# A change to a kernel

A Trainium2 kernel in raw Bass. Each change is traced through the code before it is run; then its result is given, and at the end why.

## The inputs

From the reference program:

~~~python
kernel_name = 'mk_adj_resnorm_d1_adj_r2_044b35'
_drawn_inputs = setup_inputs
def setup_inputs(seed: int=0):
    np.random.seed(seed)
    _w = jnp.asarray
    def _rec_inputs():
        import jax
        import jax.numpy as jnp
        _gk = jax.random.key(seed)
        x = -0.0005207 + 1.001 * jax.random.normal(jax.random.fold_in(_gk, 1), (4096, 128), jnp.float32)
        _a = jax.random.bernoulli(jax.random.fold_in(_gk, 2), 0.00390625, (4096, 4096))
        adj = _a.astype(jnp.int32)
        return (x, adj)
    x, adj = _rec_inputs()
    def _L0_gnn_setup():
        import jax, jax.numpy as jnp
        import numpy as np
        N = 4096
        IN_F = 128
        OUT_F = 128
        ALPHA = 0.2
        NEG_INF = -1000000000000.0
        def _xavier(key, shape, gain=1.414):
            fan_in, fan_out = (shape[0], shape[1])
            bound = gain * np.sqrt(6.0 / (fan_in + fan_out))
            return jax.random.uniform(key, shape, jnp.float32, -bound, bound)
        key = jax.random.key(seed)
        k1, k2, k3, k4 = jax.random.split(key, 4)
        inp = jax.random.normal(k1, (N, IN_F), jnp.float32)
        adj = jax.random.randint(k2, (N, N), 0, 2, jnp.int32)
        W = _xavier(k3, (IN_F, OUT_F))
        a = _xavier(k4, (2 * OUT_F, 1))
        return {'inp': inp, 'adj': adj, 'W': W, 'a': a}
    _L0_gnn_all = _L0_gnn_setup()
    _L0_gnn_in = {k: v for k, v in _L0_gnn_all.items() if k in ('W', 'a')}
    del _L0_gnn_all
    return {'x': x, 'adj': adj, 'L0_gnn_W': _L0_gnn_in['W'], 'L0_gnn_a': _L0_gnn_in['a']}
def setup_inputs(seed=0):
    import zlib
    import numpy as np
    out = dict(_drawn_inputs(seed))
    spreads = {}
    factors = {}
    for name, (base, spread) in spreads.items():
        noise = np.random.default_rng([zlib.crc32(name.encode()), seed]).standard_normal(out[name].shape)
        drawn = base * np.exp(spread * noise) if base else spread * noise
        out[name] = jnp.asarray(drawn.astype(out[name].dtype))
    for name, factor in factors.items():
        out[name] = (out[name] * factor).astype(out[name].dtype)
    return out
~~~

## The kernel

This version passes the check below. Parts that the changes do not touch are left out, as marked.

~~~python
from contextlib import ExitStack
import numpy as np
import concourse.bass as bass
from concourse import mybir
F32 = mybir.dt.float32
BF16 = mybir.dt.bfloat16
I32 = mybir.dt.int32
ALU = mybir.AluOpType
ACT = mybir.ActivationFunctionType
AX = mybir.AxisListType
P = 128
N = 4096
TILES = 8
ROWS = TILES * P
HALF = ROWS // 2
CHUNKS = N // ROWS
STEPS = N // P
PAIR = 2
UNITS = STEPS // PAIR
ADJ_RING = 4
BODY = ADJ_RING
TURNS = UNITS // BODY
MASK_RING = BODY
P_RING = PAIR * BODY
TAIL = (range(0, 2), range(2, 4), range(4, 6), range(6, 7), range(7, 8))
GROUPS = len(TAIL)
GROUPED = 8
LAST_SLOT = P + 2
TINY = float(np.finfo(np.float32).tiny)
WARMING = 7
TOTALS_AT = 7
EXP_AT = 1
RESIDUAL_AT, MOMENTS_AT, RESULT_AT = 3, 4, 6
CUT_AT, TURN_AT, TURNED_AT = 1, 2, 7
YW = P + 1
HW = P + 2
YS = 132
BANK = 512
SLOT = 256
ALPHA = 0.2
LIFT = 60.0
CUT = float(np.exp(np.float64(LIFT + 1.0)))
OPEN = 1.0e27
EPS = 1e-5
FIRST = 2 * P
PIECES = ((0, FIRST), (FIRST, ROWS), (ROWS, 2 * ROWS), (2 * ROWS, 3 * ROWS), (3 * ROWS, 4 * ROWS))
R_PIECES = (slice(0, FIRST), slice(ROWS - FIRST, ROWS), slice(FIRST, ROWS - FIRST))
Y_GROUP = 4
def gat_layer(nc, x_rows, x_cols, packed, adj, out, r_dram):
    with ExitStack() as ctx:
        def sb(name, shape, dt=F32):
            return ctx.enter_context(nc.sbuf_tensor(name, shape, dt))
        def sem(name):
            return ctx.enter_context(nc.semaphore(name))
        xT = sb("xT", [P, N])
# ... lines 56 to 82 left out
        p_ring = sb("p_ring", [P, P_RING, ROWS])
# ... lines 84 to 86 left out
        scale = sb("scale", [P, TILES])
# ... lines 88 to 91 left out
        resid = sb("resid", [P, ROWS])
        stats = sb("stats", [P, TILES, 6])
        moments = sb("moments", [P, TILES, 2])
        eps_col = sb("eps_col", [P, 1])
        var_eps = sb("var_eps", [P, TILES])
        power = sb("power", [P, TILES])
        rstd = sb("rstd", [P, TILES])
        res = sb("res", [P, 2, ROWS])
        floored = sb("floored", [P, TILES])
        open_h = sb("open_h", [P, ROWS])
        mean_exp = sb("mean_exp", [P, P])
        mean_part = sb("mean_part", [P, P])
        lonely = sb("lonely", [P, P])
        ps = ctx.enter_context(nc.psum_tensor("ps", [P, 8 * BANK], F32))
        def acc(chunk):
            half = (chunk % 2) * 4 * BANK
            return ps[:, half:half + 4 * BANK].rearrange("p (n c) -> p n c", c=SLOT)
        def sums(c, tiles):
            if c == CHUNKS - 1 and tiles[0] in (0, TILES - 1):
                bank = ps[:, 4 * BANK:4 * BANK + 3 * LAST_SLOT].rearrange("p (n c) -> p n c", c=LAST_SLOT)
                return bank[:, 0:2] if tiles[0] == 0 else bank[:, 2:3]
            return acc(c)[:, tiles[0]:tiles[-1] + 1]
        def sums_of(c, n):
            if c == CHUNKS - 1 and n in (0, 1):
                return sums(c, TAIL[0])[:, n]
            return sums(c, range(n, n + 1))[:, 0]
        y3 = y[:, :].rearrange("p (t c) -> p t c", c=YS)
        f = y3[:, :, P]
        wa_ps = ps[:, BANK:BANK + 2]
        max_ps = ps[:, BANK:BANK + P]
        s1_ps = (ps[:, 3 * BANK:3 * BANK + FIRST], ps[:, 2 * BANK:2 * BANK + FIRST], ps[:, BANK:2 * BANK])
        r_turned_ps = ps[0:STEPS, 4 * BANK:4 * BANK + P]
        hsum_ps = ps[:, 5 * BANK:5 * BANK + P]
        warm_ps = ps[:, 0:BANK]
        w_landed = sem("w_landed")
# ... lines 127 to 130 left out
        stored = [sem("stored0"), sem("stored1")]
# ... lines 132 to 164 left out
        mask_ready = sem("mask_ready")
        p_ready = sem("p_ready")
        piece_ready = sem("piece_ready")
        p_used = sem("p_used")
# ... lines 169 to 177 left out
        stats_ready = sem("stats_ready")
        moments_ready = sem("moments_ready")
        var_ready = sem("var_ready")
        rstd_ready = sem("rstd_ready")
        res_ready = sem("res_ready")
        last_res_ready = sem("last_res_ready")
        mean_exp_ready = sem("mean_exp_ready")
        mean_part_ready = sem("mean_part_ready")
        mean_low_ready = sem("mean_low_ready")
        lonely_ready = sem("lonely_ready")
        floor_ready = sem("floor_ready")
        last_scale_ready = sem("last_scale_ready")
        last_empty_found = sem("last_empty_found")
        last_open_ready = sem("last_open_ready")
        last_exp_ready = sem("last_exp_ready")
        last_x_ready = sem("last_x_ready")
        last_part_ready = sem("last_part_ready")
        last_resid_ready = sem("last_resid_ready")
        last_stats_ready = sem("last_stats_ready")
        last_moments_ready = sem("last_moments_ready")
        last_var_ready = sem("last_var_ready")
        last_rstd_ready = sem("last_rstd_ready")
        block = ctx.enter_context(nc.Block())
        @block.sync
        def _(sp):
            for i, (lo, hi) in enumerate(PIECES):
                sp.dma_start(xT[:, lo:hi], x_cols[:, lo:hi]).then_inc(xT_landed[i], 16)
            for k in range(PAIR):
                sp.dma_start(adj_ring[:, 0, k], adj[0][:, k]).then_inc(first_adj[k], 16)
            for s in range(1, ADJ_RING):
                sp.dma_start(adj_ring[:, s], adj[s]).then_inc(adj_landed[s], 16)
            with sp.Fori(1, CHUNKS * TURNS) as turn:
                for s in range(BODY):
                    sp.wait_ge(mask_ready, turn * BODY + (s - ADJ_RING + 1))
                    sp.dma_start(adj_ring[:, s], adj[bass.ds(turn * BODY + s, 1)].rearrange("u p k i -> p (u k) i")
                                 ).then_inc(adj_landed[s], 16)
            for g in range(GROUPS):
                cols = slice(TAIL[g][0] * P, (TAIL[g][-1] + 1) * P)
                sp.wait_ge(last_res_ready, g + 1)
                sp.dma_start(out[CHUNKS - 1][:, cols], res[:, (CHUNKS - 1) % 2, cols]).then_inc(last_stored, 16)
            sp.wait_ge(last_stored, 16 * GROUPS)
        @block.gpsimd
        def _(pool):
            pool.wait_ge(xsum_done, CHUNKS)
            nc.gpsimd.tensor_tensor(x_pair[:], x_part[:, 0:2], x_part[:, 2:4], ALU.add).then_inc(xsum_added, 1)
            pool.wait_ge(xsum_added, 1)
            nc.gpsimd.tensor_tensor(x_sum[:], x_pair[:, 0:1], x_pair[:, 1:2], ALU.add).then_inc(xsum_added, 1)
            pool.wait_ge(xsum_added, 2)
            pool.wait_ge(consts_set, 1)
            nc.gpsimd.tensor_scalar(x_sum_wide[:], ones_sq[:], x_sum[:], None, ALU.mult).then_inc(xsum_spread, 1)
            def make_y(tiles):
                nc.gpsimd.tensor_tensor(y3[:, tiles, 0:P], y3[:, tiles, 0:P],
                                        f[:, tiles].unsqueeze(2).broadcast_to([P, tiles.stop - tiles.start, P]), ALU.mult
                                        ).then_inc(y_ready, 1)
            pool.wait_ge(qf_ready, 2)
            pool.wait_ge(h_copied[0], 1)
            make_y(slice(0, 2))
            make_y(slice(2, Y_GROUP))
            pool.wait_ge(r_rows_ready, 1)
            pool.dma_start(r_dram, r_turned_sb[:]).then_inc(r_stored, 16)
            pool.wait_ge(r_stored, 16)
            r_line = r_dram.rearrange("t p -> (t p)").unsqueeze(0)
            pool.dma_start(r[:, ROWS:N], r_line[:, ROWS:N].broadcast_to([P, N - ROWS])).then_inc(r_landed, 16)
            for c in range(2):
                pool.dma_start(x_sb[:, c], x_rows[c]).then_inc(x_landed[c], 16)
            def rows_of(tensor, tiles):
                return tensor[:, tiles[0] * P:(tiles[-1] + 1) * P]
            def new_h(g, before, tiles):
                t = slice(tiles[0], tiles[-1] + 1)
                pool.wait_ge(scale_ready, g + 1)
                pool.wait_ge(num_ready, g + 1)
                if before:
                    pool.wait_ge(resid_ready, before)
                nc.gpsimd.tensor_tensor(rows_of(h_new, tiles).rearrange("p (n c) -> p n c", c=P),
                                        rows_of(num, tiles).rearrange("p (n c) -> p n c", c=P),
                                        scale[:, t].unsqueeze(2).broadcast_to([P, len(tiles), P]), ALU.mult
                                        ).then_inc(h_new_ready, 1)
            def inverse_deviation(g, before, tiles):
                t = slice(tiles[0], tiles[-1] + 1)
                pool.wait_ge(moments_ready, g + 1)
                nc.gpsimd.tensor_scalar(var_eps[:, t], moments[:, t, 1], EPS, None, ALU.add).then_inc(var_ready, 1)
                pool.wait_ge(var_ready, g + 1)
                if before:
                    pool.wait_ge(res_ready, before)
                nc.gpsimd.tensor_tensor(rstd[:, t], var_eps[:, t], power[:, t], ALU.pow).then_inc(rstd_ready, 1)
            for c in range(CHUNKS - 1):
                new_h(c, c, range(TILES))
                pool.wait_ge(part_ready, c + 1)
                if c + 2 < CHUNKS:
                    pool.dma_start(x_sb[:, c % 2], x_rows[c + 2]).then_inc(x_landed[c % 2], 16)
                inverse_deviation(c, c, range(TILES))
                pool.wait_ge(res_ready, c + 1)
                pool.dma_start(out[c], res[:, c % 2]).then_inc(stored[c % 2], 16)
            for g in range(GROUPS):
                t = slice(TAIL[g][0], TAIL[g][-1] + 1)
                pool.wait_ge(last_var_ready, g + 1)
                if g == 0:
                    pool.wait_ge(res_ready, CHUNKS - 1)
                nc.gpsimd.tensor_tensor(rstd[:, t], var_eps[:, t], power[:, t], ALU.pow).then_inc(last_rstd_ready, 1)
            pool.wait_ge(stored[0], 32)
            pool.wait_ge(stored[1], 16)
        @block.scalar
        def _(act):
            act.dma_start(weights[:], packed).then_inc(w_landed, 16)
            act.wait_ge(consts_set, 1)
            nc.scalar.activation(table_junk[:], eps_col[:], ACT.Exp)
            def sum_of_x(c):
                if c == 0:
                    act.wait_ge(xT_landed[0], 16)
                act.wait_ge(xT_landed[c + 1], 16)
                if c >= 1:
                    act.wait_ge(xsum_done, c)
                nc.scalar.activation(x_copy[:], xT[:, c * ROWS:(c + 1) * ROWS], ACT.Identity, accum_out=x_part[:, c:c + 1]
                                     ).then_inc(xsum_done, 1)
            def copy_h(c):
                act.wait_ge(h_summed, c + 1)
                act.wait_ge(scores_copied, c + 1)
                nc.scalar.copy(y3[:, c * TILES:(c + 1) * TILES, 0:P], acc(c)[:, :, 0:P]).then_inc(h_copied[1], 1)
            sum_of_x(0)
            sum_of_x(1)
# ... lines 298 to 301 left out
            def first_rows(piece):
                act.wait_ge(s1_summed, piece + 1)
                nc.scalar.activation(r[:, R_PIECES[piece]], s1_ps[piece], ACT.Exp, bias=q_bias[:], scale=-(1.0 - ALPHA)
                                     ).then_inc(r_raw, 1)
            act.wait_ge(bias_ready, 1)
            first_rows(0)
            act.wait_ge(scores_copied, CHUNKS)
            nc.scalar.activation(q[:], s2, ACT.Exp, bias=q_bias[:], scale=1.0 - ALPHA).then_inc(qf_ready, 1)
            act.wait_ge(bias_ready, 2)
            nc.scalar.activation(f, s2, ACT.Exp, bias=f_bias[:], scale=ALPHA).then_inc(qf_ready, 1)
            first_rows(1)
            first_rows(2)
            def mask(s, landed):
                act.wait_ge(adj_landed[s], landed)
                nc.scalar.activation(mask_ring[:, s], adj_ring[:, s], ACT.Relu, scale=OPEN).then_inc(mask_ready, 1)
            def scale_y(t, column):
                return nc.scalar.activation(y3[:, t, 0:P], y3[:, t, 0:P], ACT.Copy, scale=column)
            def first_y(group):
                act.wait_ge(qf_ready, 2)
                act.wait_ge(h_copied[0], group // 4 + 1)
                act.wait_ge(h_copied[1], 2)
                for t in range(group * Y_GROUP, (group + 1) * Y_GROUP):
                    u = scale_y(t, y3[:, t, P:P + 1])
                u.then_inc(y_scaled, 1)
            def exp_of_h(g, before, tiles):
                cols = slice(tiles[0] * P, (tiles[-1] + 1) * P)
                act.wait_ge(h_new_ready, g + 1)
                if before:
                    act.wait_ge(part_ready, before)
                nc.scalar.activation(exp_h[:, cols], h_new[:, cols], ACT.Exp).then_inc(exp_ready, 1)
            for k in range(PAIR):
                act.wait_ge(adj_landed[1], 16)
                if k == 1:
                    act.wait_ge(first_mask, PAIR)
                m = nc.scalar.activation(mask_ring[:, 1, k], adj_ring[:, 1, k], ACT.Relu, scale=OPEN)
                if k == 0:
                    m.then_inc(second_mask, 1)
                else:
                    m.then_inc(mask_ready, 2)
            first_y(1)
            mask(2, 16)
            first_y(2)
            mask(3, 16)
            first_y(3)
            act.wait_ge(scores_copied, CHUNKS)
            nc.scalar.activation(r_cols[:], s1, ACT.Exp, bias=q_bias[:], scale=-(1.0 - ALPHA)).then_inc(r_cols_raw, 1)
            def adj_count(turn, s):
                return turn * 16 if s == 0 else turn * 16 + 16
            def turn_of_masks(turn, exp_of=None, y_groups=()):
                for s in range(BODY):
                    act.wait_ge(p_ready, turn * (PAIR * BODY) + PAIR * (s - MASK_RING + 1))
                    mask(s, adj_count(turn, s))
                    if exp_of is not None and s == EXP_AT:
                        exp_of_h(exp_of, exp_of, range(TILES))
                    if s in y_groups:
                        first_y(y_groups[s])
# ... lines 358 to 360 left out
            for c in range(1, CHUNKS):
                turn_of_masks(c * TURNS)
                turn_of_masks(c * TURNS + 1, c - 1)
                with act.Fori(c * TURNS + 2, (c + 1) * TURNS) as turn:
                    turn_of_masks(turn)
            act.wait_ge(hsum_copied, 1)
            nc.scalar.activation(mean_exp[:], h_sum[:], ACT.Exp, scale=1.0 / N).then_inc(mean_exp_ready, 1)
            c = CHUNKS - 1
            for g in range(GROUPS):
                cols = slice(TAIL[g][0] * P, (TAIL[g][-1] + 1) * P)
                act.wait_ge(floor_ready, g + 1)
                nc.scalar.activation(open_h[:, cols].rearrange("p (n c) -> p n c", c=P), sums(c, TAIL[g])[:, :, 0:P], ACT.Relu
                                     ).then_inc(last_open_ready, 1)
                act.wait_ge(last_scale_ready, g + 1)
                act.wait_ge(part_ready, CHUNKS - 1)
                for n in TAIL[g]:
                    e = nc.scalar.activation(exp_h[:, n * P:(n + 1) * P], sums_of(c, n)[:, 0:P], ACT.Exp, scale=scale[:, n:n + 1])
                e.then_inc(last_exp_ready, 1)
        @block.vector
        def _(dve):
            nc.vector.memset(warm[:], 0.0).then_inc(warm_set, 1)
            nc.vector.memset(power[:], -0.5)
            nc.vector.memset(ones_sq[:], 1.0)
            nc.vector.memset(eps_col[:], EPS).then_inc(consts_set, 1)
            dve.wait_ge(wa_summed, 1)
            nc.vector.tensor_copy(w_ext[:, P:HW], wa_ps).then_inc(wa_set, 1)
            dve.wait_ge(wa_set, 1)
            dve.wait_ge(consts_set, 1)
            nc.vector.tensor_scalar(wa1_wide[:], ones_sq[:], w_ext[:, P + 1:HW], None, ALU.mult).then_inc(wa1_spread, 1)
            def copy_scores(c):
                dve.wait_ge(h_summed, c + 1)
                nc.vector.tensor_copy(scores[:, c * TILES:(c + 1) * TILES, :], acc(c)[:, :, P:HW]).then_inc(scores_copied, 1)
            def copy_h(c):
                nc.vector.tensor_copy(y3[:, c * TILES:(c + 1) * TILES, 0:P], acc(c)[:, :, 0:P]).then_inc(h_copied[0], 1)
            copy_scores(0)
            copy_h(0)
# ... lines 397 to 399 left out
            dve.wait_ge(scores_copied, CHUNKS - 1)
            nc.vector.reduce_max(part_max[:, 0:1], s2[:, 0:STEPS - TILES], AX.X).then_inc(part_max_done, 1)
            dve.wait_ge(part_max_done, 1)
            nc.vector.tensor_scalar(peak[:], ident, part_max[:, 0:1], None, ALU.mult).then_inc(peak_set, 1)
            dve.wait_ge(h_summed, CHUNKS)
            nc.vector.reduce_max(part_max[:, 1:2], acc(CHUNKS - 1)[:, :, P], AX.X).then_inc(part_max_done, 1)
            dve.wait_ge(peak_set, 1)
            dve.wait_ge(part_max_done, 2)
# ... lines 408 to 412 left out
            dve.wait_ge(top_found, 1)
            nc.vector.tensor_scalar(q_bias[:], top[:], -(1.0 - ALPHA), LIFT, ALU.mult, ALU.add).then_inc(bias_ready, 1)
            nc.vector.tensor_scalar(f_bias[:], top[:], -ALPHA, None, ALU.mult).then_inc(bias_ready, 1)
            def first_mask_of(k):
                dve.wait_ge(first_adj[k], 16)
                nc.vector.tensor_scalar(mask_ring[:, 0, k], adj_ring[:, 0, k], OPEN, 0.0, ALU.mult, ALU.max).then_inc(first_mask, 1)
            def weigh(rows, k, q_col):
                m = mask_ring[:, (k // PAIR) % MASK_RING, k % PAIR]
                nc.vector.scalar_tensor_tensor(p_ring[:, k % P_RING], rows, q_col, m, ALU.max, ALU.min).then_inc(p_ready, 1)
            first_mask_of(0)
            for piece, cols in enumerate(R_PIECES):
                dve.wait_ge(r_raw, piece + 1)
                nc.vector.tensor_scalar(r[:, cols], r[:, cols], CUT, None, ALU.min).then_inc(r_ready, 1)
                if piece == 0:
                    dve.wait_ge(qf_ready, 1)
# ... lines 428 to 430 left out
                nc.vector.scalar_tensor_tensor(p_ring[:, 0, cols], r[:, cols], q[:, 0:1], mask_ring[:, 0, 0, cols],
                                               ALU.max, ALU.min).then_inc(p_ready if last else piece_ready, 1)
            first_mask_of(1)
            def totals(c, g, before, tiles):
                a = acc(c)
                t = slice(tiles[0], tiles[-1] + 1)
                nc.vector.tensor_scalar(empty[:, t], a[:, t, P], 0.0, None, ALU.is_equal).then_inc(empty_found, 1)
                dve.wait_ge(empty_found, g + 1)
                nc.vector.scalar_tensor_tensor(total[:, t], empty[:, t], float(N), a[:, t, P], ALU.mult, ALU.add
# ... lines 440 to 443 left out
                for n in tiles:
                    if n == tiles[1]:
                        dve.wait_ge(total_done, g + 1)
                        nc.vector.reciprocal(scale[:, t], total[:, t]).then_inc(scale_ready, 1)
                    u = nc.vector.scalar_tensor_tensor(num[:, n * P:(n + 1) * P], h_sum[:], empty[:, n:n + 1], a[:, n, 0:P],
                                                       ALU.mult, ALU.add)
                u.then_inc(num_ready, 1)
            def residual(g, c, tiles):
                cols = slice(tiles[0] * P, (tiles[-1] + 1) * P)
                dve.wait_ge(exp_ready, g + 1)
                dve.wait_ge(x_landed[c % 2], 16 * (c // 2 + 1))
                nc.vector.scalar_tensor_tensor(part_sum[:, cols], exp_h[:, cols], 1.0, x_sb[:, c % 2, cols], ALU.min, ALU.add
                                               ).then_inc(part_ready, 1)
                dve.wait_ge(part_ready, g + 1)
                nc.vector.scalar_tensor_tensor(resid[:, cols], h_new[:, cols], 0.0, part_sum[:, cols], ALU.max, ALU.add
                                               ).then_inc(resid_ready, 1)
            def row_moments(g, tiles):
                dve.wait_ge(resid_ready, g + 1)
                for n in tiles:
                    u = nc.vector.bn_stats(stats[:, n], resid[:, n * P:(n + 1) * P])
                u.then_inc(stats_ready, 1)
                dve.wait_ge(stats_ready, g + 1)
                for n in tiles:
                    u = nc.vector.bn_aggr(moments[:, n], stats[:, n])
                u.then_inc(moments_ready, 1)
            def normalise(c, tiles):
                for n in tiles:
                    cols = slice(n * P, (n + 1) * P)
                    u = nc.vector.tensor_scalar(res[:, c % 2, cols], resid[:, cols], moments[:, n, 0:1], rstd[:, n:n + 1],
                                                ALU.subtract, ALU.mult)
                return u
            for c in range(CHUNKS):
# ... lines 476 to 478 left out
                for k in range(PAIR * BODY):
# ... lines 480 to 486 left out
                    elif step == PAIR + 1:
                        dve.wait_ge(mask_ready, 2)
                    elif step % PAIR == 0:
                        dve.wait_ge(mask_ready, step // PAIR + 1)
                    if step >= P_RING:
                        dve.wait_ge(p_used, step - P_RING + 1)
                    weigh(rows, k, q[:, k:k + 1])
                    if c >= 1 and k == TOTALS_AT:
                        dve.wait_ge(p_used, c * STEPS)
                        totals(c - 1, c - 1, c - 1, range(TILES))
                def turn_of_steps(turn, between):
                    for k in range(PAIR * BODY):
                        if k % PAIR == 0:
                            dve.wait_ge(mask_ready, turn * BODY + (c * UNITS + k // PAIR + 1))
                        dve.wait_ge(p_used, turn * (PAIR * BODY) + (c * STEPS + k - P_RING + 1))
                        weigh(rows, k, q[:, bass.ds(turn * (PAIR * BODY) + k, 1)])
                        if between:
                            between(k)
                def last_stages(k):
                    if k == RESIDUAL_AT:
                        residual(c - 1, c - 1, range(TILES))
                    if k == MOMENTS_AT:
                        row_moments(c - 1, range(TILES))
                    if k == RESULT_AT:
                        dve.wait_ge(rstd_ready, c)
                        if c - 1 >= 2:
                            dve.wait_ge(stored[(c - 1) % 2], 16 * ((c - 1) // 2))
                        normalise(c - 1, range(TILES)).then_inc(res_ready, 1)
                def turn_rows(k):
                    if k == CUT_AT:
                        dve.wait_ge(r_cols_raw, 1)
                        nc.vector.tensor_scalar(r_cols[:], r_cols[:], CUT, None, ALU.min).then_inc(r_cols_cut, 1)
                    if k == TURNED_AT:
                        dve.wait_ge(r_turned, 1)
                        nc.vector.tensor_copy(r_turned_sb[:], r_turned_ps).then_inc(r_rows_ready, 1)
                turn_of_steps(1, last_stages if c >= 1 else turn_rows)
                with dve.Fori(2, TURNS) as turn:
                    turn_of_steps(turn, None)
                if c == 0:
                    dve.wait_ge(hsum_summed, 1)
                    nc.vector.tensor_copy(h_sum[:], hsum_ps).then_inc(hsum_copied, 1)
            c = CHUNKS - 1
            dve.wait_ge(mean_exp_ready, 1)
            nc.vector.tensor_scalar(mean_part[:], h_sum[:], 1.0 / N, 0.0, ALU.mult, ALU.max).then_inc(mean_part_ready, 1)
            nc.vector.tensor_scalar(mean_exp[:], mean_exp[:], 1.0, 1.0, ALU.min, ALU.subtract).then_inc(mean_low_ready, 1)
            dve.wait_ge(mean_part_ready, 1)
            dve.wait_ge(mean_low_ready, 1)
            nc.vector.tensor_tensor(lonely[:], mean_part[:], mean_exp[:], ALU.add).then_inc(lonely_ready, 1)
            dve.wait_ge(lonely_ready, 1)
            dve.wait_ge(x_landed[c % 2], 16 * (c // 2 + 1))
            def last_totals(g):
                t = slice(TAIL[g][0], TAIL[g][-1] + 1)
                dve.wait_ge(last_sums, g + 1)
                if g == 0:
                    dve.wait_ge(h_new_ready, c)
                nc.vector.tensor_scalar(floored[:, t], sums(c, TAIL[g])[:, :, P], TINY, None, ALU.max).then_inc(floor_ready, 1)
                dve.wait_ge(floor_ready, g + 1)
                nc.vector.reciprocal(scale[:, t], floored[:, t]).then_inc(last_scale_ready, 1)
                nc.vector.tensor_scalar(empty[:, t], floored[:, t], TINY, None, ALU.is_equal).then_inc(last_empty_found, 1)
            def last_rows(g):
                dve.wait_ge(last_empty_found, g + 1)
                for n in TAIL[g]:
                    cols = slice(n * P, (n + 1) * P)
                    u = nc.vector.scalar_tensor_tensor(num[:, cols], lonely[:], empty[:, n:n + 1], x_sb[:, c % 2, cols],
                                                       ALU.mult, ALU.add)
                u.then_inc(last_x_ready, 1)
                cols = slice(TAIL[g][0] * P, (TAIL[g][-1] + 1) * P)
                dve.wait_ge(last_exp_ready, g + 1)
                dve.wait_ge(last_x_ready, g + 1)
                nc.vector.scalar_tensor_tensor(part_sum[:, cols], exp_h[:, cols], 1.0, num[:, cols], ALU.min, ALU.add
                                               ).then_inc(last_part_ready, 1)
                dve.wait_ge(last_part_ready, g + 1)
                dve.wait_ge(last_open_ready, g + 1)
                for n in TAIL[g]:
                    cols = slice(n * P, (n + 1) * P)
                    u = nc.vector.scalar_tensor_tensor(resid[:, cols], open_h[:, cols], scale[:, n:n + 1], part_sum[:, cols],
                                                       ALU.mult, ALU.add)
                u.then_inc(last_resid_ready, 1)
            def last_moments(g):
                t = slice(TAIL[g][0], TAIL[g][-1] + 1)
                dve.wait_ge(last_resid_ready, g + 1)
                for n in TAIL[g]:
                    u = nc.vector.bn_stats(stats[:, n], resid[:, n * P:(n + 1) * P])
                u.then_inc(last_stats_ready, 1)
                dve.wait_ge(last_stats_ready, g + 1)
                for n in TAIL[g]:
                    u = nc.vector.bn_aggr(moments[:, n], stats[:, n])
                u.then_inc(last_moments_ready, 1)
                dve.wait_ge(last_moments_ready, g + 1)
                nc.vector.tensor_scalar(var_eps[:, t], moments[:, t, 1], EPS, None, ALU.add).then_inc(last_var_ready, 1)
            for g in range(GROUPS + 1):
                if g < GROUPS:
                    last_totals(g)
                    last_rows(g)
                    last_moments(g)
                if g >= 1:
                    dve.wait_ge(last_rstd_ready, g)
                    if g == 1:
                        dve.wait_ge(stored[c % 2], 16)
                    normalise(c, TAIL[g - 1]).then_inc(last_res_ready, 1)
        @block.tensor
        def _(pe):
            pe.wait_ge(warm_set, 1)
            for _ in range(WARMING):
                nc.tensor.matmul(warm_ps, warm[:, 0:P], warm[:], start=True, stop=True)
            pe.wait_ge(w_landed, 16)
            nc.tensor.matmul(wa_ps, wT, a_sb, start=True, stop=True).then_inc(wa_summed, 1)
            for _ in range(2):
                nc.tensor.matmul(warm_ps, warm[:, 0:P], warm[:], start=True, stop=True)
# ... lines 596 to 613 left out
            def sum_rows(piece):
                lo, hi = R_PIECES[piece].start, R_PIECES[piece].stop
                for at in range(lo, hi, FIRST):
                    m = nc.tensor.matmul(s1_ps[piece][:, at - lo:at - lo + FIRST], wa1_wide[:], xT[:, at:at + FIRST],
                                         start=True, stop=True)
                m.then_inc(s1_summed, 1)
            sum_rows(0)
            pe.wait_ge(consts_set, 1)
            pe.wait_ge(peak_set, 2)
            nc.tensor.matmul(max_ps, ones_sq[:], peak[:], start=True, stop=True).then_inc(max_spread, 1)
            sum_rows(1)
            pe.wait_ge(top_found, 1)
            sum_rows(2)
            def add_up(c, k, tiles, y_tile, first):
                for n in tiles:
                    m = nc.tensor.matmul(sums_of(c, n)[:, 0:YW], p_ring[:, k % P_RING, n * P:(n + 1) * P], y_tile,
                                         start=(first and n % 2 == 0), stop=True, skip_group_check=True)
                return m
            for c in range(CHUNKS):
                if c == 1:
                    pe.wait_ge(hsum_copied, 1)
                if c >= 2:
                    pe.wait_ge(num_ready, c - 1)
                for k in range(PAIR * BODY):
                    tiles = range(TILES)
                    if c == 0 and k == 0:
# ... lines 640 to 647 left out
                    if c == 0 and k == Y_GROUP:
                        pe.wait_ge(y_scaled, 1)
                    pe.wait_ge(p_ready, c * STEPS + k + 1)
                    add_up(c, k, tiles, y3[:, k, 0:YW], k == 0).then_inc(p_used, 1)
                if c == 0:
                    for k in range(PAIR * BODY, 2 * PAIR * BODY):
                        if k % Y_GROUP == 0:
                            pe.wait_ge(y_scaled, k // Y_GROUP)
                        pe.wait_ge(p_ready, k + 1)
                        add_up(c, k, range(TILES), y3[:, k, 0:YW], False).then_inc(p_used, 1)
                        if k == PAIR * BODY + TURN_AT:
                            pe.wait_ge(r_cols_cut, 1)
                            pe.wait_ge(h_copied[1], 2)
                            pe.wait_ge(scores_copied, CHUNKS)
                            nc.tensor.transpose(r_turned_ps, r_cols[:], ident).then_inc(r_turned, 1)
                            pe.wait_ge(xsum_spread, 1)
                            nc.tensor.matmul(hsum_ps, x_sum_wide[:], w_ext[:, 0:P], start=True, stop=True
                                             ).then_inc(hsum_summed, 1)
                turns = TURNS - 1 if c == CHUNKS - 1 else TURNS
                with pe.Fori(2 if c == 0 else 1, turns) as turn:
                    for k in range(PAIR * BODY):
                        if c == 0 and k % Y_GROUP == 0:
                            pe.wait_ge(y_scaled, turn * (PAIR * BODY // Y_GROUP) + k // Y_GROUP)
                        pe.wait_ge(p_ready, turn * (PAIR * BODY) + (c * STEPS + k + 1))
                        add_up(c, k, range(TILES), y[:, bass.ds(turn * (PAIR * BODY * YS) + k * YS, YW)], False
                               ).then_inc(p_used, 1)
            c = CHUNKS - 1
            for k in range(STEPS - PAIR * BODY, STEPS - GROUPED):
                pe.wait_ge(p_ready, c * STEPS + k + 1)
                add_up(c, k, range(TILES), y3[:, k, 0:YW], False).then_inc(p_used, 1)
            for g in range(GROUPS):
                if TAIL[g][0] == TILES - 1:
                    pe.wait_ge(last_exp_ready, 1)
                for k in range(STEPS - GROUPED, STEPS):
                    if g == 0:
                        pe.wait_ge(p_ready, c * STEPS + k + 1)
                    m = add_up(c, k, TAIL[g], y3[:, k, 0:YW], False)
                m.then_inc(last_sums, 1)
def kernel(x, adj, L0_gnn_W, L0_gnn_a):
# ... lines 687 to 698 left out
    aps = [nc.dram_tensor(n, list(v.shape), mybir.dt.from_np(v.dtype), kind="ExternalInput").ap() for n, v in arrays.items()]
    out = nc.dram_tensor("out", [CHUNKS, P, ROWS], F32, kind="ExternalOutput").ap()
    r_dram = nc.dram_tensor("r_dram", [STEPS, P], F32, kind="Internal").ap()
# ... lines 702 to 705 left out
~~~

## The check

Each version is built for the chip and then run in the instruction-level simulator with its race detector on. The run must end, and the outputs must be finite and agree with the reference within bounds. A version can fail by a data race, a semaphore race, a deadlock, NaN or inf, wrong values, a read of memory that it has not written, or a refusal by the build. The simulator fills memory that was never written with NaN and refuses most reads of bytes that still belong to an earlier tile.

## Change 1, to the kernel above

~~~diff
--- before.py
+++ after.py
@@ -22,10 +22,12 @@
 TURNS = UNITS // BODY
 MASK_RING = BODY
 P_RING = PAIR * BODY
-TAIL = (range(0, 2), range(2, 4), range(4, 6), range(6, 7), range(7, 8))
+TAIL = (range(0, 3), range(3, 4), range(4, 5), range(5, 6), range(6, 7), range(7, 8))
 GROUPS = len(TAIL)
-GROUPED = 8
+LATE = 4
+GROUPED = P_RING + LATE
 LAST_SLOT = P + 2
+LAST_HOME = ((4, 0), (4, 1), (4, 2), (5, 0), (6, 0), (5, 1), (6, 1), (7, 0))
 TINY = float(np.finfo(np.float32).tiny)
 WARMING = 7
 TOTALS_AT = 7
@@ -102,19 +104,23 @@
         mean_exp = sb("mean_exp", [P, P])
         mean_part = sb("mean_part", [P, P])
         lonely = sb("lonely", [P, P])
+        minus_mean = sb("minus_mean", [P, TILES])
+        shift = sb("shift", [P, TILES])
         ps = ctx.enter_context(nc.psum_tensor("ps", [P, 8 * BANK], F32))
         def acc(chunk):
             half = (chunk % 2) * 4 * BANK
             return ps[:, half:half + 4 * BANK].rearrange("p (n c) -> p n c", c=SLOT)
-        def sums(c, tiles):
-            if c == CHUNKS - 1 and tiles[0] in (0, TILES - 1):
-                bank = ps[:, 4 * BANK:4 * BANK + 3 * LAST_SLOT].rearrange("p (n c) -> p n c", c=LAST_SLOT)
-                return bank[:, 0:2] if tiles[0] == 0 else bank[:, 2:3]
-            return acc(c)[:, tiles[0]:tiles[-1] + 1]
+        def last_sums_of(tiles):
+            bank, slot = LAST_HOME[tiles[0]]
+            at = bank * BANK + slot * LAST_SLOT
+            return ps[:, at:at + len(tiles) * LAST_SLOT].rearrange("p (n c) -> p n c", c=LAST_SLOT)
         def sums_of(c, n):
-            if c == CHUNKS - 1 and n in (0, 1):
-                return sums(c, TAIL[0])[:, n]
-            return sums(c, range(n, n + 1))[:, 0]
+            return last_sums_of(range(n, n + 1))[:, 0] if c == CHUNKS - 1 else acc(c)[:, n]
+        def p_of(c, k):
+            if c == CHUNKS - 1 and k >= STEPS - LATE:
+                at = (k - (STEPS - LATE)) * ROWS
+                return xT[:, at:at + ROWS]
+            return p_ring[:, k % P_RING]
         y3 = y[:, :].rearrange("p (t c) -> p t c", c=YS)
         f = y3[:, :, P]
         wa_ps = ps[:, BANK:BANK + 2]
@@ -181,6 +187,7 @@
         rstd_ready = sem("rstd_ready")
         res_ready = sem("res_ready")
         last_res_ready = sem("last_res_ready")
+        final_res_ready = sem("final_res_ready")
         mean_exp_ready = sem("mean_exp_ready")
         mean_part_ready = sem("mean_part_ready")
         mean_low_ready = sem("mean_low_ready")
@@ -196,7 +203,9 @@
         last_stats_ready = sem("last_stats_ready")
         last_moments_ready = sem("last_moments_ready")
         last_var_ready = sem("last_var_ready")
+        minus_mean_ready = sem("minus_mean_ready")
         last_rstd_ready = sem("last_rstd_ready")
+        shift_ready = sem("shift_ready")
         block = ctx.enter_context(nc.Block())
         @block.sync
         def _(sp):
@@ -213,7 +222,10 @@
                                  ).then_inc(adj_landed[s], 16)
             for g in range(GROUPS):
                 cols = slice(TAIL[g][0] * P, (TAIL[g][-1] + 1) * P)
-                sp.wait_ge(last_res_ready, g + 1)
+                if g < GROUPS - 1:
+                    sp.wait_ge(last_res_ready, g + 1)
+                else:
+                    sp.wait_ge(final_res_ready, 1)
                 sp.dma_start(out[CHUNKS - 1][:, cols], res[:, (CHUNKS - 1) % 2, cols]).then_inc(last_stored, 16)
             sp.wait_ge(last_stored, 16 * GROUPS)
         @block.gpsimd
@@ -268,12 +280,19 @@
                 inverse_deviation(c, c, range(TILES))
                 pool.wait_ge(res_ready, c + 1)
                 pool.dma_start(out[c], res[:, c % 2]).then_inc(stored[c % 2], 16)
+            pool.wait_ge(res_ready, CHUNKS - 1)
             for g in range(GROUPS):
                 t = slice(TAIL[g][0], TAIL[g][-1] + 1)
+                if g < GROUPS - 1:
+                    pool.wait_ge(last_moments_ready, g + 1)
+                    nc.gpsimd.tensor_scalar(var_eps[:, t], moments[:, t, 1], EPS, None, ALU.add).then_inc(last_var_ready, 1)
+                    nc.gpsimd.tensor_scalar(minus_mean[:, t], moments[:, t, 0], -1.0, None, ALU.mult).then_inc(minus_mean_ready, 1)
                 pool.wait_ge(last_var_ready, g + 1)
-                if g == 0:
-                    pool.wait_ge(res_ready, CHUNKS - 1)
                 nc.gpsimd.tensor_tensor(rstd[:, t], var_eps[:, t], power[:, t], ALU.pow).then_inc(last_rstd_ready, 1)
+                if g < GROUPS - 1:
+                    pool.wait_ge(minus_mean_ready, g + 1)
+                    pool.wait_ge(last_rstd_ready, g + 1)
+                    nc.gpsimd.tensor_tensor(shift[:, t], minus_mean[:, t], rstd[:, t], ALU.mult).then_inc(shift_ready, 1)
             pool.wait_ge(stored[0], 32)
             pool.wait_ge(stored[1], 16)
         @block.scalar
@@ -369,13 +388,22 @@
             for g in range(GROUPS):
                 cols = slice(TAIL[g][0] * P, (TAIL[g][-1] + 1) * P)
                 act.wait_ge(floor_ready, g + 1)
-                nc.scalar.activation(open_h[:, cols].rearrange("p (n c) -> p n c", c=P), sums(c, TAIL[g])[:, :, 0:P], ACT.Relu
+                nc.scalar.activation(open_h[:, cols].rearrange("p (n c) -> p n c", c=P), last_sums_of(TAIL[g])[:, :, 0:P], ACT.Relu
                                      ).then_inc(last_open_ready, 1)
                 act.wait_ge(last_scale_ready, g + 1)
                 act.wait_ge(part_ready, CHUNKS - 1)
                 for n in TAIL[g]:
                     e = nc.scalar.activation(exp_h[:, n * P:(n + 1) * P], sums_of(c, n)[:, 0:P], ACT.Exp, scale=scale[:, n:n + 1])
                 e.then_inc(last_exp_ready, 1)
+                if g >= 1:
+                    act.wait_ge(shift_ready, g)
+                    if g == 1:
+                        act.wait_ge(stored[c % 2], 16)
+                    for n in TAIL[g - 1]:
+                        cols = slice(n * P, (n + 1) * P)
+                        u = nc.scalar.activation(res[:, c % 2, cols], resid[:, cols], ACT.Identity, bias=shift[:, n:n + 1],
+                                                 scale=rstd[:, n:n + 1])
+                    u.then_inc(last_res_ready, 1)
         @block.vector
         def _(dve):
             nc.vector.memset(warm[:], 0.0).then_inc(warm_set, 1)
@@ -416,9 +444,11 @@
             def first_mask_of(k):
                 dve.wait_ge(first_adj[k], 16)
                 nc.vector.tensor_scalar(mask_ring[:, 0, k], adj_ring[:, 0, k], OPEN, 0.0, ALU.mult, ALU.max).then_inc(first_mask, 1)
-            def weigh(rows, k, q_col):
+            def weigh(rows, k, q_col, p_tile=None):
                 m = mask_ring[:, (k // PAIR) % MASK_RING, k % PAIR]
-                nc.vector.scalar_tensor_tensor(p_ring[:, k % P_RING], rows, q_col, m, ALU.max, ALU.min).then_inc(p_ready, 1)
+                if p_tile is None:
+                    p_tile = p_ring[:, k % P_RING]
+                nc.vector.scalar_tensor_tensor(p_tile, rows, q_col, m, ALU.max, ALU.min).then_inc(p_ready, 1)
             first_mask_of(0)
             for piece, cols in enumerate(R_PIECES):
                 dve.wait_ge(r_raw, piece + 1)
@@ -520,12 +550,18 @@
                         dve.wait_ge(r_turned, 1)
                         nc.vector.tensor_copy(r_turned_sb[:], r_turned_ps).then_inc(r_rows_ready, 1)
                 turn_of_steps(1, last_stages if c >= 1 else turn_rows)
-                with dve.Fori(2, TURNS) as turn:
+                with dve.Fori(2, TURNS - 1 if c == CHUNKS - 1 else TURNS) as turn:
                     turn_of_steps(turn, None)
                 if c == 0:
                     dve.wait_ge(hsum_summed, 1)
                     nc.vector.tensor_copy(h_sum[:], hsum_ps).then_inc(hsum_copied, 1)
             c = CHUNKS - 1
+            for k in range(STEPS - PAIR * BODY, STEPS):
+                if k % PAIR == 0:
+                    dve.wait_ge(mask_ready, c * UNITS + k // PAIR + 1)
+                if k < STEPS - LATE:
+                    dve.wait_ge(p_used, c * STEPS + k - P_RING + 1)
+                weigh(r[:, c * ROWS:(c + 1) * ROWS], k, q[:, k:k + 1], p_of(c, k))
             dve.wait_ge(mean_exp_ready, 1)
             nc.vector.tensor_scalar(mean_part[:], h_sum[:], 1.0 / N, 0.0, ALU.mult, ALU.max).then_inc(mean_part_ready, 1)
             nc.vector.tensor_scalar(mean_exp[:], mean_exp[:], 1.0, 1.0, ALU.min, ALU.subtract).then_inc(mean_low_ready, 1)
@@ -539,7 +575,7 @@
                 dve.wait_ge(last_sums, g + 1)
                 if g == 0:
                     dve.wait_ge(h_new_ready, c)
-                nc.vector.tensor_scalar(floored[:, t], sums(c, TAIL[g])[:, :, P], TINY, None, ALU.max).then_inc(floor_ready, 1)
+                nc.vector.tensor_scalar(floored[:, t], last_sums_of(TAIL[g])[:, :, P], TINY, None, ALU.max).then_inc(floor_ready, 1)
                 dve.wait_ge(floor_ready, g + 1)
                 nc.vector.reciprocal(scale[:, t], floored[:, t]).then_inc(last_scale_ready, 1)
                 nc.vector.tensor_scalar(empty[:, t], floored[:, t], TINY, None, ALU.is_equal).then_inc(last_empty_found, 1)
@@ -563,7 +599,6 @@
                                                        ALU.mult, ALU.add)
                 u.then_inc(last_resid_ready, 1)
             def last_moments(g):
-                t = slice(TAIL[g][0], TAIL[g][-1] + 1)
                 dve.wait_ge(last_resid_ready, g + 1)
                 for n in TAIL[g]:
                     u = nc.vector.bn_stats(stats[:, n], resid[:, n * P:(n + 1) * P])
@@ -572,18 +607,16 @@
                 for n in TAIL[g]:
                     u = nc.vector.bn_aggr(moments[:, n], stats[:, n])
                 u.then_inc(last_moments_ready, 1)
-                dve.wait_ge(last_moments_ready, g + 1)
-                nc.vector.tensor_scalar(var_eps[:, t], moments[:, t, 1], EPS, None, ALU.add).then_inc(last_var_ready, 1)
-            for g in range(GROUPS + 1):
-                if g < GROUPS:
-                    last_totals(g)
-                    last_rows(g)
-                    last_moments(g)
-                if g >= 1:
-                    dve.wait_ge(last_rstd_ready, g)
-                    if g == 1:
-                        dve.wait_ge(stored[c % 2], 16)
-                    normalise(c, TAIL[g - 1]).then_inc(last_res_ready, 1)
+            for g in range(GROUPS):
+                last_totals(g)
+                last_rows(g)
+                last_moments(g)
+            n = TILES - 1
+            dve.wait_ge(last_moments_ready, GROUPS)
+            nc.vector.tensor_scalar(var_eps[:, n:], moments[:, n:, 1], EPS, None, ALU.add).then_inc(last_var_ready, 1)
+            dve.wait_ge(last_rstd_ready, GROUPS)
+            dve.wait_ge(stored[c % 2], 16)
+            normalise(c, TAIL[-1]).then_inc(final_res_ready, 1)
         @block.tensor
         def _(pe):
             pe.wait_ge(warm_set, 1)
@@ -626,8 +659,9 @@
             sum_rows(2)
             def add_up(c, k, tiles, y_tile, first):
                 for n in tiles:
-                    m = nc.tensor.matmul(sums_of(c, n)[:, 0:YW], p_ring[:, k % P_RING, n * P:(n + 1) * P], y_tile,
-                                         start=(first and n % 2 == 0), stop=True, skip_group_check=True)
+                    slot = LAST_HOME[n][1] if c == CHUNKS - 1 else n % 2
+                    m = nc.tensor.matmul(sums_of(c, n)[:, 0:YW], p_of(c, k)[:, n * P:(n + 1) * P], y_tile,
+                                         start=(first and slot == 0), stop=True, skip_group_check=True)
                 return m
             for c in range(CHUNKS):
                 if c == 1:
@@ -663,7 +697,7 @@
                             pe.wait_ge(xsum_spread, 1)
                             nc.tensor.matmul(hsum_ps, x_sum_wide[:], w_ext[:, 0:P], start=True, stop=True
                                              ).then_inc(hsum_summed, 1)
-                turns = TURNS - 1 if c == CHUNKS - 1 else TURNS
+                turns = (STEPS - GROUPED) // (PAIR * BODY) if c == CHUNKS - 1 else TURNS
                 with pe.Fori(2 if c == 0 else 1, turns) as turn:
                     for k in range(PAIR * BODY):
                         if c == 0 and k % Y_GROUP == 0:
@@ -672,12 +706,14 @@
                         add_up(c, k, range(TILES), y[:, bass.ds(turn * (PAIR * BODY * YS) + k * YS, YW)], False
                                ).then_inc(p_used, 1)
             c = CHUNKS - 1
-            for k in range(STEPS - PAIR * BODY, STEPS - GROUPED):
+            for k in range((STEPS - GROUPED) // (PAIR * BODY) * PAIR * BODY, STEPS - GROUPED):
                 pe.wait_ge(p_ready, c * STEPS + k + 1)
                 add_up(c, k, range(TILES), y3[:, k, 0:YW], False).then_inc(p_used, 1)
             for g in range(GROUPS):
-                if TAIL[g][0] == TILES - 1:
-                    pe.wait_ge(last_exp_ready, 1)
+                if LAST_HOME[TAIL[g][0]] == (5, 1):
+                    pe.wait_ge(last_exp_ready, 2)
+                if LAST_HOME[TAIL[g][0]] == (6, 1):
+                    pe.wait_ge(last_exp_ready, 3)
                 for k in range(STEPS - GROUPED, STEPS):
                     if g == 0:
                         pe.wait_ge(p_ready, c * STEPS + k + 1)
~~~

### Trace

1. Hunks in order.
 - Constants: `TAIL` has six groups (tiles 0-2, then 3, 4, 5, 6, 7), so `GROUPS` = 6. `LATE` = 4 and `GROUPED` = 8 + 4 = 12. `LAST_HOME` maps tiles to (bank, slot).
 - SBUF: new `minus_mean` and `shift`, each [P, 8].
 - PSUM and rings: `sums` becomes `last_sums_of`. `p_of` sends steps 28..31 of chunk 3 into `xT`.
 - Semaphores: `final_res_ready`, `minus_mean_ready`, `shift_ready`.
 - SP: the last store waits on `final_res_ready`.
 - GpSimd: computes `var_eps`, `minus_mean`, `rstd`, `shift` for groups 0..4, and only `rstd` for group 5.
 - ScalarE: writes `res` for groups 0..4.
 - VectorE: the last eight weigh steps are unrolled. Only group 5 keeps `var_eps` and `normalise` here.
 - TensorE: `add_up` start rule, loop bounds, two waits on `last_exp_ready`.

2. Do the TensorE steps of chunk 3 cover 0..31 once? The first eight are in Python. `(STEPS - GROUPED) // (PAIR * BODY)` = 20 // 8 = 2, so `Fori(1, 2)` runs turn 1, k 8..15. The Python range is 16..19. Each group then runs 20..31. `p_used` reaches 96 + 20 = 116. Every tile gets all 32 steps.

3. Do VectorE steps match? The loop becomes `Fori(2, 3)`, steps 16..23, then 24..31 unrolled. At k = 24 the wait is `p_used` >= 96 + 24 - 8 + 1 = 113; at k = 27 it is 116, exactly what step 19 gives. Steps 28..31 skip the wait. Slots for 20..27 are 4..7 and 0..3, and nothing overwrites them, so all six groups may reread them. The masks need `mask_ready` 61..64. ScalarE's last turn waits for at most `p_ready` 15*8 + 0 = 120, reached after step 23. No cycle.

4. Is `xT` free when step 28 writes `xT[:, 0:1024]`? Its readers are the ScalarE sums and the TensorE products. The former reach VectorE by `xsum_done` >= 4, `xsum_spread`, `hsum_summed`. The latter precede matmuls whose `p_used` VectorE has awaited, and the Trainium skill's TensorE page says matmuls complete in program order. `xT` is [P, 4096] float32, so four 1024-column tiles fit exactly. TensorE reads them after `p_ready` 125..128. Closed.

5. PSUM homes. Three slots of 130 columns take 390 of 512. At k = 0 the order is tile 0 (bank 4, start), 1, 2, tile 3 (bank 5, start), tile 4 (bank 6, start), 5, 6 without start, tile 7 (bank 7, start). Each bank is cleared once, before its other tiles' first write, and those find clear bits. The Trainium skill's PSUM page makes such a write overwrite, and this idiom is legal for disjoint columns. Chunk 1's readers of banks 4..7 end before `num_ready` >= 2.

6. Can a tail matmul meet a reader in its bank? Group 3 (tile 5, bank 5) waits `last_exp_ready` 2: tile 3's ScalarE reads are done, and VectorE's `floored` read precedes `floor_ready`, which ScalarE awaited. Group 4 (tile 6, bank 6) waits for 3, covering tile 4. Group 5 is alone in bank 7. Banks 4, 5 and 6 are distinct for groups 0..2. ScalarE reads a group only after VectorE's read of it. Closed.

7. Does ScalarE's new wait deadlock? At g = 1 it signals exp 2, then waits `shift_ready` 1, which needs group 0's moments only. At g = 2 it signals exp 3 before waiting for 2. At g = 5 it signals exp 6, then waits for 5. No wait needs something behind it.

8. New reads and writes of SBUF. ScalarE's `res[:, 1, ...]` follows `stored[1]` >= 16, chunk 1's store. `resid` and `rstd` reach it through `last_moments_ready`, `last_rstd_ready`, `shift_ready`. GpSimd rewrites `var_eps` and `rstd` after `res_ready` 3, past chunk 2's uses. `res = resid*rstd - mean*rstd` is the same normalisation. All GpSimd operands are SBUF. `last_res_ready` comes from ScalarE alone (five), and `final_res_ready` from VectorE alone.

9. Who increments `last_var_ready`? GpSimd for g = 0..4:
`nc.gpsimd.tensor_scalar(var_eps[:, t], ...).then_inc(last_var_ready, 1)`
and VectorE once:
`nc.vector.tensor_scalar(var_eps[:, n:], ...).then_inc(last_var_ready, 1)`.
GpSimd waits `pool.wait_ge(last_var_ready, g + 1)` in every group. Can VectorE's increment arrive before GpSimd's fifth? VectorE waits for `last_moments_ready` 6, its own. Group 5's rows need `last_sums` 6 and `last_exp_ready` 6. ScalarE gives exp 6 after its g = 4 body, which waited `shift_ready` 4, that is GpSimd's g = 3. Nothing there needs GpSimd's g = 4 addition.

10. Values: with GpSimd's groups 0..3 done the count is 4. GpSimd issues the addition on `var_eps[:, 6]` and waits for 5. If VectorE's group 5 increment lands first, the count is 5 and the wait opens while column 6 is unfinished, so `pow` may read it early. Two unordered increments can meet one wait. In usual timing GpSimd's short addition wins by most of a group of VectorE work, but no semaphore enforces that. The g = 5 wait for 6 needs all increments and is sound; for g = 0..3 exp 6 requires `shift_ready` 4, so VectorE cannot be early.

11. Does another edge close it? VectorE's only wait on GpSimd's tail is `dve.wait_ge(last_rstd_ready, GROUPS)`, after its increment. GpSimd's `last_moments_ready` wait orders VectorE before GpSimd, not the reverse. Not closed. `minus_mean_ready`, `last_rstd_ready` and `shift_ready` each have one incrementing engine. The `last_res_ready` stream was split between engines; this one was not.

12. Weighing: step coverage, the reuse of `xT`, PSUM homes and the dependency graph hold. The left-out lines are taken not to use the removed `sums`. The one fault is the shared `last_var_ready` at GpSimd's wait for 5, an ordering fault that exists on the semaphore graph even if the simulated timing gives right values. The forecast is a semaphore race; the remaining chance is that the detector follows only the increment that actually arrived.

Verdict before the run: it fails with a semaphore race (chance of passing: 20 in 100).

### Result

The version failed with a semaphore race.

~~~text
SemaphoreRace: DVE (I-1397) increments semaphore 184:last_var_ready from 5 to 6 and is not ordered after Pool (I-212)'s wait for it >= 5, which can be met by Pool (I-209) (incremented it to 5) and also by this update: on hardware the wait may pass after either.
~~~

## Trying a fix

Steps 9 to 11 found this fault: DVE's I-1397, the addition on `var_eps[:, n:]`, and Pool's I-209 both raise semaphore 184, `last_var_ready`, so either can satisfy Pool's I-212 wait for 5. VectorE's one increment needs its own semaphore, which adds no wait on GpSimd's work.

~~~diff
--- before.py
+++ after.py
@@ -204,4 +204,5 @@
         last_moments_ready = sem("last_moments_ready")
         last_var_ready = sem("last_var_ready")
+        final_var_ready = sem("final_var_ready")
         minus_mean_ready = sem("minus_mean_ready")
         last_rstd_ready = sem("last_rstd_ready")
@@ -288,5 +289,8 @@
                     nc.gpsimd.tensor_scalar(var_eps[:, t], moments[:, t, 1], EPS, None, ALU.add).then_inc(last_var_ready, 1)
                     nc.gpsimd.tensor_scalar(minus_mean[:, t], moments[:, t, 0], -1.0, None, ALU.mult).then_inc(minus_mean_ready, 1)
-                pool.wait_ge(last_var_ready, g + 1)
+                if g < GROUPS - 1:
+                    pool.wait_ge(last_var_ready, g + 1)
+                else:
+                    pool.wait_ge(final_var_ready, 1)
                 nc.gpsimd.tensor_tensor(rstd[:, t], var_eps[:, t], power[:, t], ALU.pow).then_inc(last_rstd_ready, 1)
                 if g < GROUPS - 1:
@@ -614,5 +618,5 @@
             n = TILES - 1
             dve.wait_ge(last_moments_ready, GROUPS)
-            nc.vector.tensor_scalar(var_eps[:, n:], moments[:, n:, 1], EPS, None, ALU.add).then_inc(last_var_ready, 1)
+            nc.vector.tensor_scalar(var_eps[:, n:], moments[:, n:, 1], EPS, None, ALU.add).then_inc(final_var_ready, 1)
             dve.wait_ge(last_rstd_ready, GROUPS)
             dve.wait_ge(stored[c % 2], 16)
~~~

`last_var_ready` is now raised only by GpSimd, to 5, and its waits ask for 1 to 5. `final_var_ready` is raised once by VectorE, and GpSimd awaits it before group 5's `pow`. No wait is added before VectorE's addition, so no cycle appears. One more semaphore takes the number just above 184 or so, below 256. The remaining risk is a second fault behind this one, in the PSUM homes or the left-out lines. Chance of passing: 90 in 100.

The patched version passed the check.

The run confirms that the race on `last_var_ready` is gone and that no second fault shows in the simulator; the patched version was not run on a chip. The patch cures the fault: GpSimd alone raises `last_var_ready`, and VectorE alone raises `final_var_ready`. It gives up no overlap and no part of the change, only one more semaphore. Another mend would be to make VectorE wait for `last_var_ready` >= 5 before its addition: its increment would then be ordered after the five that GpSimd's wait counts, but VectorE would be held for GpSimd's work.

## Why change 1 failed

Where every increment adds 1, as here, an increment that a wait for at least a count did not count is safe only when it is ordered after the wait or after the increments that the wait counted. This follows from how such a wait works: it sees a total, not who raised it. VectorE's increment was ordered after neither. Before the change VectorE alone raised `last_var_ready`, so its own order protected every wait.

Harm on a chip is not settled (not run). An early wait would let `pow` follow the addition on column 6 unfenced. But both start at partition 0, so the same Q7 core writes and reads it, and the Trainium skill's GPSIMD page describes stale reads across different cores.

The trace in hindsight. The forecast was right. Steps 9 to 11 decided it, and they hold on the semaphore graph. Step 10's "`pow` may read it early" is unproved for a chip, since one core handles both accesses. Step 12's doubt about a detector that follows only the arriving increment is settled: the race was reported although GpSimd's own increment had met the wait. The pass of the patched version agrees with steps 2 to 8 as far as the simulator goes. It also bears out step 12's assumption that the left-out lines do not need the removed `sums`, and no race came up over step 4's `xT` readers, some of which may stand in left-out lines.

To carry over. When a change moves most groups of a counted stage to another engine and leaves the last group behind, list every incrementer of each semaphore and test, for each wait, whether every increment that it does not count is ordered after the wait or after the increments that it counts.
